# A change to a kernel

A Trainium2 kernel in raw Bass. Each change is traced through the code before it is run; then its result is given, and at the end why.

## The inputs

The reference program's inputs, by name, type and shape:

~~~text
x: float32 [2, 512, 256]
ctx_1024: float32 [2, 1024, 256]
L0_xattn_Wq: float32 [16, 256, 16]
L0_xattn_bq: float32 [16, 16]
L0_xattn_Wk: float32 [16, 256, 16]
L0_xattn_bk: float32 [16, 16]
L0_xattn_Wv: float32 [16, 256, 16]
L0_xattn_bv: float32 [16, 16]
L0_xattn_Wo: float32 [256, 256]
L0_xattn_bo: float32 [256]
L0_ffn_router_w: float32 [8, 256]
L0_ffn_w_fc: float32 [8, 256, 1024]
L0_ffn_b_fc: float32 [8, 1024]
L0_ffn_w_proj: float32 [8, 1024, 256]
L0_ffn_b_proj: float32 [8, 256]
~~~

## The kernel

This version passes the check below.

~~~python
from contextlib import ExitStack
import numpy as np
import concourse.bass as bass
from concourse import mybir
F32 = mybir.dt.float32
BF16 = mybir.dt.bfloat16
U32 = mybir.dt.uint32
I32 = mybir.dt.int32
ALU = mybir.AluOpType
ACT = mybir.ActivationFunctionType
AX_X = mybir.AxisListType.X
P = 128
BANK = 512
EPS = 1e-5
PART_PAIRS = [(0, 0), (0, 1), (0, 2), (1, 0), (1, 1), (2, 0)]
class Lane:
    def __init__(self, sem):
        self.sem = sem
        self.count = 0
        self.program = []
        self.passed = {}
    def do(self, fn):
        self.program.append(fn)
    def done(self, fn):
        self.count += 1
        self.program.append(lambda e: fn(e).then_inc(self.sem, 1))
        return (self.sem, self.count)
    def dma(self, fn, sem):
        sem.count += 16
        self.program.append(lambda e: fn(e).then_inc(sem.sem, 16))
        return (sem.sem, sem.count)
    def wait(self, *tokens):
        for sem, value in tokens:
            if self.passed.get(id(sem), 0) < value:
                self.passed[id(sem)] = value
                self.program.append(lambda e, s=sem, v=value: e.wait_ge(s, v))
    def step(self, fn):
        token = self.done(fn)
        self.wait(token)
        return token
    def emit(self, engine):
        for fn in self.program:
            fn(engine)
class DmaCount:
    def __init__(self, sem):
        self.sem = sem
        self.count = 0
def xattn_moe_block(nc, x, ctx_t, wq, bq, wk, bk, wv, bv, wo, bo, router_t, w1, w_proj, b_proj, out):
    N, E = x.shape
    T = ctx_t.shape[1]
    B = 2
    S, TB = N // B, T // B
    H, D = 16, 16
    NE, HID, _ = w_proj.shape
    EC = E // P
    NT = N // P
    TT = T // P
    ST = S // P
    KT = TB // P
    HG = 4
    NG = H // HG
    HPM = P // D
    NPART = 3
    STACK = D * len(PART_PAIRS)
    HC = HID // P
    SCALE = 1.0 / np.sqrt(D)
    TOKEN = E + NE
    ROW = TOKEN + 8
    TOP = 2
    SLOTS = TOP * N // P + NE - 1
    ctx = ExitStack()
    with ctx:
        def sb(name, shape, dt=F32):
            return ctx.enter_context(nc.sbuf_tensor(name, shape, dt))
        def sem(name):
            return ctx.enter_context(nc.semaphore(name))
        x_sb = sb("x_sb", [P, NT, E])
        xn = sb("xn", [P, NT, ROW])
        xT = sb("xT", [P, EC, N])
        ctx_p = sb("ctx_p", [P, EC * T])
        ctxT = ctx_p[:, :].rearrange("p (c t) -> p c t", c=EC)
        prob = ctx_p[:, :].rearrange("p (r h s) -> p r h s", r=2, h=HG)
        wq_sb, wk_sb, wv_sb, wo_sb = (sb(n, [P, EC, E]) for n in ("wq_sb", "wk_sb", "wv_sb", "wo_sb"))
        bq_sb, bk_sb = sb("bq_sb", [P, EC]), sb("bk_sb", [P, EC])
        bv_sb, bo_sb = sb("bv_sb", [P, E]), sb("bo_sb", [P, E])
        k_stack = sb("k_stack", [P, B, H, TB], BF16)
        q_stack = sb("q_stack", [P, H, N], BF16)
        v_ones = sb("v_ones", [P, TT, H, 2 * D])
        parts = sb("parts", [P, 2, NPART, 1024], BF16)
        rest = sb("rest", [P, 2, 1024])
        ident = sb("ident", [P, P])
        ident_b = sb("ident_b", [P, P], BF16)
        eps_sb = sb("eps_sb", [P, 1])
        stats = sb("stats", [P, NT, 6])
        mv = sb("mv", [P, NT, 2])
        rstd = sb("rstd", [P, NT])
        mx_half = sb("mx_half", [P, 2, HG * ST, 2])
        neg_f = sb("neg_f", [P, 2, HG * ST])
        neg_p = sb("neg_p", [P, ST, NPART, HG], BF16)
        negT = sb("negT", [NPART * HG, 2, S], BF16)
        oT = rest[:, 1, 0:S]
        rsum = sb("rsum", [P, ST * HG])
        keys = k_stack[:, :, :, :].rearrange("p b h t -> p (b h t)").bitcast(F32)
        w_pr_sb = keys[:, 0:NE * HC * E]
        W1 = EC * HID + HC
        vflat = v_ones[:, :, :, :].rearrange("p t h d -> p (t h d)")
        W1_BUFS = vflat.shape[1] // W1
        w1_sb = [vflat[:, r * W1:(r + 1) * W1] for r in range(W1_BUFS)]
        qflat = q_stack[:, :, :].rearrange("p h t -> p (h t)").bitcast(F32)
        X_BUFS = 3
        sizes = [ROW] * X_BUFS + [E] * 2 + [HC * P] * 2 + [E] * 2
        starts = [sum(sizes[:n]) for n in range(len(sizes))]
        assert starts[-1] + sizes[-1] <= qflat.shape[1]
        pieces = [qflat[:, a:a + n] for a, n in zip(starts, sizes)]
        row_sb, pieces = pieces[:X_BUFS], pieces[X_BUFS:]
        rowT = [v.rearrange("p (c t) -> p c t", c=EC) for v in pieces[0:2]]
        hidT = [v.rearrange("p (c t) -> p c t", c=HC) for v in pieces[2:4]]
        y_sb = pieces[4:6]
        b_pr_sb = sb("b_pr_sb", [NE, E])
        spare = parts[:, :, :, :].rearrange("p r a t -> p (r a t)").bitcast(F32)
        used = 0
        def late(shape, dt=F32):
            nonlocal used
            n = int(np.prod(shape[1:]))
            view = spare[:, used:used + n]
            used += n
            view = view if dt == F32 else view.bitcast(dt)
            axes = "abcd"[:len(shape) - 1]
            return view.rearrange(f"p ({' '.join(axes)}) -> p {' '.join(axes)}", **dict(zip(axes, shape[1:])))
        router_sb = sb("router_sb", [P, EC, NE])
        logit = late([P, NT, NE])
        gate = late([P, NT, NE])
        red = late([P, NT])
        top8 = late([P, NT, 8])
        idx8 = late([P, NT, 8], U32)
        idxf = late([P, NT, 2])
        iota_e = late([P, NE])
        hot = late([P, 2, NT, NE])
        chosen = late([P, NT, NE])
        before = late([P, NT + 1, NE])
        place = late([P, NT, NE])
        picked = late([P, NT, NE])
        slot_f = late([P, TOP, NT])
        slot = late([P, TOP, NT], U32)
        count = late([P, NE])
        first = late([P, NE])
        region = late([P, NE])
        sel = late([P, SLOTS, NE])
        row_f = late([P, SLOTS])
        row0 = late([P, SLOTS], I32)
        multiples = late([P, NE, NT])
        over = late([P, NE, NT])
        tiles = late([P, NE])
        ends = late([P, NE])
        upto = late([P, NE, NE])
        upto_t = late([P, NE, NE])
        number = late([P, SLOTS, NE])
        passed = late([P, SLOTS, NE + 1])
        mine = late([P, SLOTS, NE])
        expert_f = late([P, SLOTS])
        expert = late([P, SLOTS], I32)
        earlier = sb("earlier", [P, P])
        ones = sb("ones", [P, P])
        blank = late([P, ROW])
        token_i = late([P, NT + 1], I32)
        wt = sb("wt", [P, X_BUFS, NE])
        weight = sb("weight", [P, X_BUFS])
        token_u = sb("token_u", [P, X_BUFS], U32)
        combT = rest[0:NE, 0, :]
        ps = ctx.enter_context(nc.psum_tensor("ps", [P, 8, BANK], F32))
        ST_BANKS, MAX_BANKS, O_BANK, MISC = (0, 1, 2), (3, 4, 5), 6, 7
        pe, dve, act, pool, sp = (Lane(sem("s_" + n)) for n in ("pe", "dve", "act", "pool", "sp"))
        def dsem(name):
            return DmaCount(sem(name))
        d_x, d_wk, d_wq, d_wv, d_misc, d_out = (dsem(n) for n in ("d_x", "d_wk", "d_wq", "d_wv", "d_misc", "d_out"))
        d_blank, d_pr, d_sent, d_y0, d_add = (dsem(n) for n in ("d_blank", "d_pr", "d_sent", "d_y0", "d_add"))
        d_w1 = [dsem(f"d_w1_{r}") for r in range(W1_BUFS)]
        d_row = [dsem(f"d_row{r}") for r in range(X_BUFS)]
        d_ctx = [dsem(f"d_ctx{b}") for b in range(B)]
        cv = ctx_t.rearrange("(c p) t -> p c t", p=P)
        def w2(w):
            return w.rearrange("(c p) n -> p c n", p=P)
        got_wk = [sp.dma(lambda e: e.dma_start(wk_sb[:, :, :], w2(wk)), d_wk),
                  sp.dma(lambda e: e.dma_start(bk_sb[:, :], bk), d_wk)][-1]
        got_ctx = [sp.dma(lambda e: e.dma_start(ctxT[:, :, 0:TB], cv[:, :, 0:TB]), d_ctx[0])]
        got_x = act.dma(lambda e: e.dma_start(x_sb[:, :, :], x.rearrange("(i p) e -> p i e", p=P)), d_x)
        got_wq = [act.dma(lambda e: e.dma_start(wq_sb[:, :, :], w2(wq)), d_wq),
                  act.dma(lambda e: e.dma_start(bq_sb[:, :], bq), d_wq)][-1]
        got_ctx.append(sp.dma(lambda e: e.dma_start(ctxT[:, :, TB:T], cv[:, :, TB:T]), d_ctx[1]))
        got_wv = sp.dma(lambda e: e.dma_start(wv_sb[:, :, :], w2(wv)), d_wv)
        for dst, src in ((wo_sb[:, :, :], w2(wo)),
                         (bv_sb[:, :], bv.partition_broadcast(P)), (bo_sb[:, :], bo.partition_broadcast(P)),
                         (router_sb[:, :, :], w2(router_t)), (b_pr_sb[:, :], b_proj)):
            got_misc = sp.dma(lambda e, d=dst, s=src: e.dma_start(d, s), d_misc)
        pool.step(lambda e: e.memset(eps_sb[:, :], EPS))
        for m in (ident, ident_b):
            pool.step(lambda e, m=m: e.memset(m[:, :], 0.0))
            made_ident = pool.step(lambda e, m=m: e.affine_select(
                out=m[:, :], in_=m[:, :], compare_op=ALU.not_equal, fill=1.0, base=0,
                pattern=[[-1, P]], channel_multiplier=1))
        pair_of_ones = float(np.array([0x3F803F80], np.uint32).view(np.float32)[0])
        made_key_ones = pool.step(lambda e: e.memset(
            k_stack[STACK:STACK + NPART, :, :, :].rearrange("p b h t -> p (b h t)").bitcast(F32), pair_of_ones))
        made_v_ones = pool.step(lambda e: e.memset(v_ones[:, :, :, D:2 * D], 1.0))
        free = {bank: [] for bank in range(8)}
        def batch_tiles(b):
            return range(b * ST, (b + 1) * ST)
        def statistics(b, src, ready):
            for i in batch_tiles(b):
                dve.wait(*ready[i])
                dve.step(lambda e, i=i: e.bn_stats(stats[:, i, :], src[:, i, :]))
                last = dve.done(lambda e, i=i: e.bn_aggr(mv[:, i, :], stats[:, i, :]))
            act.wait(last, made_ident)
            rs = rstd[:, b * ST:(b + 1) * ST]
            std = act.done(lambda e: e.activation(rs, mv[:, b * ST:(b + 1) * ST, 1], ACT.Sqrt, bias=eps_sb[:, :]))
            dve.wait(std)
            dve.step(lambda e: e.reciprocal(rs, rs))
        def layernorm(b, src, ready):
            statistics(b, src, ready)
            return {i: dve.done(lambda e, i=i: e.tensor_scalar(
                xn[:, i, 0:E], src[:, i, :], mv[:, i, 0:1], rstd[:, i:i + 1], ALU.subtract, ALU.mult))
                for i in batch_tiles(b)}
        def transpose_half(b, c, ready, bank, eng):
            pe.wait(*free[bank], made_ident)
            for j, i in enumerate(batch_tiles(b)):
                pe.wait(ready[i])
                last = pe.done(lambda e, j=j, i=i: e.transpose(
                    ps[:, bank, j * P:(j + 1) * P], xn[:, i, c * P:(c + 1) * P], ident[:, :]))
            eng.wait(last)
            dst = xT[:, c, b * S:(b + 1) * S]
            if eng is act:
                t = act.done(lambda e: e.activation(dst, ps[:, bank, :], ACT.Copy))
            else:
                t = dve.done(lambda e: e.tensor_copy(dst, ps[:, bank, :]))
            free[bank] = [t]
            return t
        d_parts = [dsem("d_parts0"), dsem("d_parts1")]
        d_stack = [dsem(f"d_stack{n}") for n in range(EC * (B + 1))]
        part_rows = [nc.dram_tensor(f"part_rows{n}", [NPART, P, 1024], BF16, kind="Internal").ap()
                     for n in range(EC * (B + 1))]
        parts_read = [None, None]
        blocks = 0
        def project(w, bias, src, cols, m, ready, banks, stack, third):
            nonlocal blocks
            slot = blocks
            r = slot % 2
            blocks += 1
            pe.wait(*ready)
            for n in range(2):
                pe.wait(*free[banks[n]])
                for c in range(EC):
                    last = pe.done(lambda e, n=n, c=c: e.matmul(
                        ps[:, banks[n], :], w[:, c, m * P:(m + 1) * P],
                        src[:, c, cols + n * BANK:cols + (n + 1) * BANK], start=c == 0, stop=c == EC - 1))
                if n == 0:
                    yield
            block = ps[:, banks[0]:banks[0] + 2, :].rearrange("p a b -> p (a b)")
            act.wait(last)
            if parts_read[r]:
                act.wait(parts_read[r])
            p1 = act.done(lambda e: e.activation(parts[:, r, 0, :], block, ACT.Identity, bias=bias[:, m:m + 1]))
            dve.wait(p1)
            left = dve.done(lambda e: e.scalar_tensor_tensor(
                rest[:, r, :], block, bias[:, m:m + 1], parts[:, r, 0, :], ALU.add, ALU.subtract))
            free[banks[0]] = free[banks[1]] = [left]
            act.wait(left)
            p2 = act.done(lambda e: e.activation(parts[:, r, 1, :], rest[:, r, :], ACT.Copy))
            third.wait(p2)
            if third is pool:
                third.wait(left)
            p3 = third.step(lambda e: e.tensor_tensor(
                parts[:, r, 2, :], rest[:, r, :], parts[:, r, 1, :], ALU.subtract))
            sp.wait(p1, p2, p3)
            kept = sp.dma(lambda e: e.dma_start(
                part_rows[slot].rearrange("a (d h) t -> (d h) a t", d=D), parts[:, r, :, :]), d_parts[r])
            parts_read[r] = kept
            sp.wait(kept)
            stack(part_rows[slot].rearrange("a (d h) t -> (a d) h t", d=D), m, d_stack[slot])
            yield
        k_ready, q_ready = {}, {}
        def fill(dst, src, first, m, done):
            return sp.dma(lambda e: e.dma_start(
                dst[first:first + src.shape[0], m * HPM:(m + 1) * HPM, :], src), done)
        def k_block(b, m, banks, third):
            def stack(src, m, done):
                for at, n in ((0, 3), (3, 2), (5, 1)):
                    k_ready[b, m] = fill(k_stack[:, b, :, :], src[0:D * n], D * at, m, done)
            return project(wk_sb, bk_sb, ctxT, b * TB, m, [got_wk, got_ctx[b]], banks, stack, third)
        def q_block(m, banks, third):
            def stack(src, m, done):
                for g, (part, _) in enumerate(PART_PAIRS):
                    q_ready[m] = fill(q_stack, src[D * part:D * (part + 1)], D * g, m, done)
            return project(wq_sb, bq_sb, xT, 0, m, [got_wq] + xT_made, banks, stack, third)
        def v_tile(t, bank):
            pe.wait(got_wv, *free[bank])
            for c in range(EC):
                last = pe.done(lambda e, c=c: e.matmul(
                    ps[:, bank, 0:E], ctxT[:, c, t * P:(t + 1) * P], wv_sb[:, c, :], start=c == 0, stop=c == EC - 1))
            act.wait(last)
            v_made[t] = act.done(lambda e: e.activation(
                v_ones[:, t, :, 0:D], ps[:, bank, 0:E].rearrange("p (h d) -> p h d", h=H), ACT.Copy))
            free[bank] = [v_made[t]]
        v_made = {}
        act.wait(got_wk)
        for _ in k_block(0, 0, (0, 1), dve):
            pass
        normed = {}
        for b in range(B):
            normed.update(layernorm(b, x_sb, [[got_x]] * NT))
        xT_made = [transpose_half(b, c, normed, 3 + 2 * c + b if c == 0 else 5 + b, act if c else dve)
                   for b in range(B) for c in range(EC)]
        act.wait(got_wq)
        for _ in q_block(0, (0, 1), dve):
            pass
        def filler():
            for part in (k_block(0, 1, (0, 1), pool), q_block(1, (6, 7), pool)):
                for _ in part:
                    yield 3
            for t in range(TT // 2):
                v_tile(t, 2)
                yield 1 + t % 2
            for part in (k_block(1, 0, (0, 1), pool), k_block(1, 1, (6, 7), pool)):
                for _ in part:
                    yield 3
            for t in range(TT // 2, TT):
                v_tile(t, 2)
                yield 1 + t % 2
        groups = B * NG
        units = [(g, hh, i, n) for g in range(groups) for hh in range(HG) for i in range(ST) for n in range(TB // BANK)]
        per_group = len(units) // groups
        per_step = per_group // KT
        LEAD = per_group + per_group // 2
        emitted = 0
        neg_made, negT_ready = {}, {}
        d_neg = [dsem("d_neg0"), dsem("d_neg1")]
        def heads(g):
            return [HG * (g % NG) + hh for hh in range(HG)]
        def max_unit():
            nonlocal emitted
            g, hh, i, n = units[emitted]
            b, h = g // NG, heads(g)[hh]
            bank = MAX_BANKS[emitted % len(MAX_BANKS)]
            pe.wait(k_ready[b, h // HPM], q_ready[h // HPM], *free[bank])
            q0 = b * S + i * P
            made = pe.done(lambda e: e.matmul(ps[:, bank, :], q_stack[0:STACK, h, q0:q0 + P],
                                              k_stack[0:STACK, b, h, n * BANK:(n + 1) * BANK], start=True, stop=True))
            dve.wait(made)
            t = dve.done(lambda e: e.tensor_reduce(mx_half[:, g % 2, hh * ST + i, n:n + 1], ps[:, bank, :],
                                                   AX_X, ALU.max))
            free[bank] = [t]
            emitted += 1
            if emitted % per_group == 0:
                negate(g, t)
        def negate(g, last_max):
            r = g % 2
            nf = neg_f[:, r, :]
            dve.wait(last_max)
            dve.step(lambda e: e.tensor_reduce(nf, mx_half[:, r, :, :], AX_X, ALU.max, negate=True))
            if g >= 1:
                dve.wait(neg_transposed[g - 1])
            for part in range(NPART):
                view = neg_p[:, :, part, :].rearrange("p i h -> p h i")
                src = nf.rearrange("p (h i) -> p h i", h=HG)
                t = dve.step(lambda e, v=view, s=src: e.tensor_copy(v, s))
                if part < NPART - 1:
                    dve.step(lambda e, v=view, s=src: e.tensor_tensor(s, s, v, ALU.subtract))
            neg_made[g] = t
        neg_transposed = {}
        def spread_max(g):
            r = g % 2
            bankT = ps[0:NPART * HG, MISC, 0:S // 2].bitcast(BF16)
            pe.wait(neg_made[g], made_ident, *free[MISC])
            for i in range(ST):
                t = pe.done(lambda e, i=i: e.transpose(
                    bankT[:, i * P:(i + 1) * P], neg_p[:, i, :, :].rearrange("p a h -> p (a h)"), ident_b[:, :]))
            neg_transposed[g] = t
            act.wait(t)
            if g >= 2:
                act.wait(negT_ready[g - 2])
            moved = act.done(lambda e: e.activation(negT[:, r, :], bankT, ACT.Copy))
            free[MISC] = [moved]
            sp.wait(moved)
            b = g // NG
            for hh, h in enumerate(heads(g)):
                negT_ready[g] = sp.dma(lambda e, hh=hh, h=h: e.dma_start(
                    q_stack[STACK:STACK + NPART, h, b * S:(b + 1) * S], negT[hh:NPART * HG:HG, r, :]), d_neg[r])
        exp_done = {}
        pv_done = {}
        turn = 0
        def score_head(step, hh):
            nonlocal turn
            g, j = step // KT, step % KT
            b, h = g // NG, heads(g)[hh]
            bank = ST_BANKS[turn % len(ST_BANKS)]
            turn += 1
            pe.wait(made_key_ones, negT_ready[g], *free[bank])
            made = pe.done(lambda e: e.matmul(
                ps[:, bank, :], k_stack[0:STACK + NPART, b, h, j * P:(j + 1) * P],
                q_stack[0:STACK + NPART, h, b * S:(b + 1) * S], start=True, stop=True))
            act.wait(made)
            if step >= 2:
                act.wait(pv_done[step - 2])
            t = act.done(lambda e: e.activation(
                prob[:, step % 2, hh, :], ps[:, bank, :], ACT.Exp, scale=float(SCALE)))
            free[bank] = [t]
            exp_done[step] = t
        def weighted_values(step):
            g, j = step // KT, step % KT
            b = g // NG
            pe.wait(v_made[b * KT + j], made_v_ones, exp_done[step])
            if j == 0:
                pe.wait(*free[O_BANK])
            for hh, h in enumerate(heads(g)):
                t = pe.done(lambda e, hh=hh, h=h: e.matmul(
                    ps[2 * D * hh:2 * D * (hh + 1), O_BANK, :], v_ones[:, b * KT + j, h, :],
                    prob[:, step % 2, hh, :], start=j == 0, stop=j == KT - 1))
            pv_done[step] = t
            if j == KT - 1:
                act.wait(t)
                if g >= 1:
                    act.wait(oT_read[g - 1])
                o_moved[g] = act.done(lambda e: e.activation(oT, ps[:, O_BANK, :], ACT.Copy))
                free[O_BANK] = [o_moved[g]]
        oT_read, o_moved, attn_made = {}, {}, {}
        def normalise(g):
            b = g // NG
            pe.wait(o_moved[g], *free[MISC])
            for i in range(ST):
                t = pe.done(lambda e, i=i: e.transpose(
                    ps[:, MISC, i * P:(i + 1) * P], oT[:, i * P:(i + 1) * P], ident[:, :]))
            oT_read[g] = t
            rows = ps[:, MISC, :].rearrange("p (i h d) -> p i h d", i=ST, h=HG)
            h0 = HG * (g % NG) * D
            dst = xn[:, b * ST:(b + 1) * ST, h0:h0 + HG * D].rearrange("p i (h d) -> p i h d", h=HG)
            rs = rsum[:, :].rearrange("p (i h) -> p i h", i=ST)
            dve.wait(t)
            dve.step(lambda e: e.reciprocal(rs, rows[:, :, :, D]))
            for i in range(ST):
                a = dve.done(lambda e, i=i: e.tensor_tensor(
                    dst[:, i, :, :], rows[:, i, :, 0:D],
                    rs[:, i, :].unsqueeze(2).to_broadcast([P, HG, D]), ALU.mult))
            attn_made[g] = a
            free[MISC] = [a]
        x1_made, h2_made, y_made = {}, {}, {}
        sent = None
        y_rows = out.rearrange("(i p) e -> i p e", p=P)
        def experts_of(b, t):
            return t[:, b * ST:(b + 1) * ST]
        def spread(t, n=NE):
            return t.unsqueeze(2).to_broadcast([P, ST, n])
        def after_attention(b, banks):
            nonlocal sent, y_kept
            tiles_b = slice(b * ST, (b + 1) * ST)
            turned = [None, None]
            pool.wait(got_misc, attn_made[(b + 1) * NG - 1])
            attn_bv = {i: pool.step(lambda e, i=i: e.tensor_tensor(xn[:, i, 0:E], xn[:, i, 0:E], bv_sb[:, :], ALU.add))
                       for i in batch_tiles(b)}
            yield
            for c in range(EC):
                turned[c] = transpose_half(b, c, attn_bv, banks[c % len(banks)], act)
                yield
            for n in range(ST // 2):
                bank = banks[n % len(banks)]
                pe.wait(*free[bank], *turned)
                for a in range(2):
                    i = b * ST + 2 * n + a
                    for c in range(EC):
                        last = pe.done(lambda e, i=i, a=a, c=c, bank=bank: e.matmul(
                            ps[:, bank, a * E:(a + 1) * E], xT[:, c, i * P:(i + 1) * P], wo_sb[:, c, :],
                            start=c == 0, stop=c == EC - 1))
                i = b * ST + 2 * n
                dve.wait(last, x_bo)
                t = dve.done(lambda e, i=i, bank=bank: e.tensor_tensor(
                    x_sb[:, i:i + 2, :], ps[:, bank, :].rearrange("p (a e) -> p a e", a=2), x_sb[:, i:i + 2, :], ALU.add))
                free[bank] = [t]
                x1_made[i] = x1_made[i + 1] = t
                yield
            statistics(b, x_sb, {i: [x1_made[i]] for i in batch_tiles(b)})
            yield
            for i in batch_tiles(b):
                h2_made[i] = dve.done(lambda e, i=i: e.tensor_scalar(
                    xn[:, i, 0:E], x_sb[:, i, :], mv[:, i, 0:1], rstd[:, i:i + 1], ALU.subtract, ALU.mult))
            yield
            for c in range(EC):
                turned[c] = transpose_half(b, c, h2_made, banks[c % len(banks)], act)
                yield
            bank = banks[0]
            pe.wait(*turned, *free[bank], got_misc)
            for i in range(ST):
                for c in range(EC):
                    last = pe.done(lambda e, i=i, c=c, bank=bank: e.matmul(
                        ps[:, bank, i * NE:(i + 1) * NE], xT[:, c, (b * ST + i) * P:(b * ST + i + 1) * P],
                        router_sb[:, c, :], start=c == 0, stop=c == EC - 1))
            lg = ps[:, bank, 0:ST * NE].rearrange("p (i e) -> p i e", i=ST)
            lb, gb, rb = logit[:, tiles_b, :], gate[:, tiles_b, :], red[:, tiles_b]
            dve.wait(last, made_consts)
            dve.step(lambda e: e.tensor_reduce(rb, lg, AX_X, ALU.max))
            t = dve.done(lambda e: e.tensor_tensor(lb, lg, spread(rb), ALU.subtract))
            free[bank] = [t]
            act.wait(t)
            t = act.done(lambda e: e.activation(gb, lb, ACT.Exp))
            yield
            dve.wait(t)
            dve.step(lambda e: e.tensor_reduce(rb, gb, AX_X, ALU.add))
            dve.step(lambda e: e.reciprocal(rb, rb))
            dve.step(lambda e: e.tensor_tensor(gb, gb, spread(rb), ALU.mult))
            for i in batch_tiles(b):
                t = dve.done(lambda e, i=i: e.max(top8[:, i, :], gate[:, i, :]))
            dve.wait(t)
            for i in batch_tiles(b):
                t = dve.done(lambda e, i=i: e.max_index(idx8[:, i, :], top8[:, i, :], gate[:, i, :]))
            dve.wait(t)
            dve.done(lambda e: e.tensor_tensor(rb, top8[:, tiles_b, 0], top8[:, tiles_b, 1], ALU.add))
            dve.step(lambda e: e.tensor_copy(idxf[:, tiles_b, :], idx8[:, tiles_b, 0:2]))
            yield
            for a in range(TOP):
                t = dve.done(lambda e, a=a: e.tensor_tensor(
                    hot[:, a, tiles_b, :], iota_e[:, :].unsqueeze(1).to_broadcast([P, ST, NE]),
                    spread(idxf[:, tiles_b, a]), ALU.is_equal))
            dve.wait(t)
            chose = dve.done(lambda e: e.tensor_tensor(
                chosen[:, tiles_b, :], hot[:, 0, tiles_b, :], hot[:, 1, tiles_b, :], ALU.add))
            bank = banks[-1]
            pe.wait(chose, made_consts, *free[bank])
            flat = chosen[:, tiles_b, :].rearrange("p i e -> p (i e)")
            pe.done(lambda e, bank=bank: e.matmul(ps[:, bank, 0:ST * NE], earlier[:, :], flat, start=True, stop=True))
            ranked = pe.done(lambda e, bank=bank: e.matmul(
                ps[:, bank, ST * NE:2 * ST * NE], ones[:, :], flat, start=True, stop=True))
            dve.step(lambda e: e.reciprocal(rb, rb))
            dve.step(lambda e: e.tensor_tensor(top8[:, tiles_b, 0:2], top8[:, tiles_b, 0:2], spread(rb, 2), ALU.mult))
            rank = ps[:, bank, 0:ST * NE].rearrange("p (i e) -> p i e", i=ST)
            total = ps[:, bank, ST * NE:2 * ST * NE].rearrange("p (i e) -> p i e", i=ST)
            dve.wait(ranked)
            for n, i in enumerate(batch_tiles(b)):
                dve.step(lambda e, i=i, n=n: e.tensor_tensor(
                    before[:, i + 1, :], before[:, i, :], total[:, n, :], ALU.add))
            dve.step(lambda e: e.tensor_tensor(place[:, tiles_b, :], before[:, tiles_b, :], rank, ALU.add))
            free[bank] = [dve.step(lambda e: e.tensor_tensor(
                place[:, tiles_b, :], place[:, tiles_b, :], region[:, :].unsqueeze(1).to_broadcast([P, ST, NE]), ALU.add))]
            for a in range(TOP):
                dve.step(lambda e, a=a: e.tensor_tensor(
                    picked[:, tiles_b, :], place[:, tiles_b, :], hot[:, a, tiles_b, :], ALU.mult))
                dve.step(lambda e, a=a: e.tensor_reduce(slot_f[:, a, tiles_b], picked[:, tiles_b, :], AX_X, ALU.add))
            slots_known = dve.done(lambda e: e.tensor_copy(slot[:, :, tiles_b], slot_f[:, :, tiles_b]))
            for a in range(TOP):
                t = dve.done(lambda e, a=a: e.tensor_tensor(
                    hot[:, a, tiles_b, :], hot[:, a, tiles_b, :], spread(top8[:, tiles_b, a]), ALU.mult))
            dve.done(lambda e: e.memset(xn[:, tiles_b, TOKEN + 1:ROW], 0.0))
            dve.wait(t)
            dve.done(lambda e: e.tensor_copy(xn[:, tiles_b, TOKEN:TOKEN + 1], token_i[:, tiles_b].unsqueeze(2)))
            comb_made = dve.done(lambda e: e.tensor_tensor(
                xn[:, tiles_b, E:TOKEN], hot[:, 0, tiles_b, :], hot[:, 1, tiles_b, :], ALU.add))
            pool.wait(comb_made, slots_known, blanked)
            for i in batch_tiles(b):
                for a in range(TOP):
                    sent = pool.dma(lambda e, i=i, a=a: e.indirect_dma_start(
                        out=rows_dram, out_offset=bass.IndirectOffsetOnAxis(ap=slot[:, a, i:i + 1], axis=0),
                        in_=xn[:, i, :], in_offset=None), d_sent)
            if b == B - 1:
                find_tiles()
            yield
            bank = banks[0]
            pe.wait(comb_made, *free[bank])
            for n, i in enumerate(batch_tiles(b)):
                last = pe.done(lambda e, n=n, i=i, bank=bank: e.transpose(
                    ps[0:NE, bank, n * P:(n + 1) * P], xn[:, i, E:TOKEN], ident[:, :]))
            act.wait(last)
            combT_made = act.done(lambda e, bank=bank: e.activation(
                combT[:, b * S:(b + 1) * S], ps[0:NE, bank, :], ACT.Copy))
            free[bank] = [combT_made]
            yield
            for n in range(ST // 2):
                bank = banks[(1 + n) % len(banks)]
                pe.wait(combT_made, *free[bank])
                for a in range(2):
                    i = b * ST + 2 * n + a
                    last = pe.done(lambda e, i=i, a=a, bank=bank: e.matmul(
                        ps[:, bank, a * E:(a + 1) * E], combT[:, i * P:(i + 1) * P], b_pr_sb[:, :],
                        start=True, stop=True))
                i = b * ST + 2 * n
                dve.wait(last)
                t = dve.done(lambda e, i=i, bank=bank: e.tensor_tensor(
                    x_sb[:, i:i + 2, :], ps[:, bank, :].rearrange("p (a e) -> p a e", a=2), x_sb[:, i:i + 2, :], ALU.add))
                free[bank] = [t]
                act.wait(t)
                for i in (i, i + 1):
                    y_kept = act.dma(lambda e, i=i: e.dma_start(y_rows[i], x_sb[:, i, :]), d_y0)
                yield
        def find_tiles():
            nonlocal expert_known, tiles_known
            wide = [P, SLOTS, NE]
            dve.step(lambda e: e.tensor_tensor(over[:, :, :], before[:, NT, :].unsqueeze(2).to_broadcast([P, NE, NT]),
                                               multiples[:, :, :], ALU.is_gt))
            dve.step(lambda e: e.tensor_reduce(tiles[:, :], over[:, :, :], AX_X, ALU.add))
            dve.step(lambda e: e.tensor_tensor(upto_t[:, :, :], upto[:, :, :],
                                               tiles[:, :].unsqueeze(1).to_broadcast([P, NE, NE]), ALU.mult))
            dve.step(lambda e: e.tensor_reduce(ends[:, :], upto_t[:, :, :], AX_X, ALU.add))
            dve.step(lambda e: e.tensor_tensor(passed[:, :, 1:NE + 1], number[:, :, :],
                                               ends[:, :].unsqueeze(1).to_broadcast(wide), ALU.is_ge))
            dve.step(lambda e: e.tensor_reduce(expert_f[:, :], passed[:, :, 1:NE + 1], AX_X, ALU.add))
            dve.step(lambda e: e.tensor_scalar(expert_f[:, :], expert_f[:, :], float(NE - 1), None, ALU.min))
            expert_known = dve.done(lambda e: e.tensor_copy(expert[:, :], expert_f[:, :]))
            dve.done(lambda e: e.tensor_tensor(mine[:, :, :], passed[:, :, 0:NE], passed[:, :, 1:NE + 1], ALU.subtract))
            dve.step(lambda e: e.tensor_tensor(first[:, :], ends[:, :], tiles[:, :], ALU.subtract))
            dve.step(lambda e: e.tensor_tensor(sel[:, :, :], mine[:, :, :],
                                               first[:, :].unsqueeze(1).to_broadcast(wide), ALU.mult))
            dve.step(lambda e: e.tensor_reduce(row_f[:, :], sel[:, :, :], AX_X, ALU.add))
            dve.step(lambda e: e.tensor_tensor(row_f[:, :], number[:, :, 0], row_f[:, :], ALU.subtract))
            dve.step(lambda e: e.tensor_scalar(row_f[:, :], row_f[:, :], float(NT - 1), float(P), ALU.min, ALU.mult))
            tiles_known = dve.step(lambda e: e.scalar_tensor_tensor(
                row0[:, :], expert_f[:, :], float(N), row_f[:, :], ALU.mult, ALU.add))
        expert_known = tiles_known = y_kept = None
        for behind in filler():
            for _ in range(behind):
                if emitted < LEAD:
                    max_unit()
                    if emitted == per_group + 8:
                        spread_max(0)
        assert emitted == LEAD
        pool.wait(*k_ready.values(), *q_ready.values())
        for k in range(NE):
            pool.step(lambda e, k=k: e.memset(iota_e[:, k:k + 1], float(k)))
            pool.step(lambda e, k=k: e.memset(region[:, k:k + 1], float(k * N)))
        for k in range(NT):
            pool.step(lambda e, k=k: e.memset(multiples[:, :, k:k + 1], float(P * k)))
        for j in range(SLOTS):
            pool.step(lambda e, j=j: e.memset(number[:, j, :], float(j)))
        for m in (upto, earlier, ones):
            pool.step(lambda e, m=m: e.memset(m[:, :], 1.0))
        pool.step(lambda e: e.affine_select(out=upto[:, :, :], in_=upto[:, :, :], compare_op=ALU.is_ge, fill=0.0,
                                            base=0, pattern=[[1, NE], [-1, NE]], channel_multiplier=0))
        pool.step(lambda e: e.affine_select(out=earlier[:, :], in_=earlier[:, :], compare_op=ALU.is_ge, fill=0.0,
                                            base=-1, pattern=[[1, P]], channel_multiplier=-1))
        pool.step(lambda e: e.memset(before[:, 0, :], 0.0))
        pool.step(lambda e: e.memset(passed[:, :, 0:1], 1.0))
        pool.step(lambda e: e.memset(blank[:, :], 0.0))
        pool.step(lambda e: e.iota(token_i[:, :], pattern=[[P, NT + 1]], base=0, channel_multiplier=1))
        made_consts = pool.step(lambda e: e.tensor_copy(blank[:, TOKEN:TOKEN + 1], token_i[:, NT:NT + 1]))
        rows_dram = nc.dram_tensor("rows_dram", [NE * N, ROW], F32, kind="Internal").ap()
        pool.dma(lambda e: e.dma_start(
            rows_dram.rearrange("(j p) n -> p j n", p=P),
            blank[:, :].unsqueeze(1).to_broadcast([P, NE * NT, ROW])), d_blank)
        blanked = pool.dma(lambda e: e.dma_start(y_rows[NT], blank[:, 0:E]), d_blank)
        pool.wait(got_misc, *normed.values())
        for i in range(NT):
            x_bo = pool.step(lambda e, i=i: e.tensor_tensor(x_sb[:, i, :], x_sb[:, i, :], bo_sb[:, :], ALU.add))
        later = iter(())
        for step in range(groups * KT):
            g, j = step // KT, step % KT
            for hh in range(HG):
                score_head(step, hh)
                if emitted < len(units):
                    max_unit()
                if hh == 1 and step >= 1:
                    weighted_values(step - 1)
            if j == 2 and g >= 1:
                normalise(g - 1)
            elif j == 5 and g + 1 < groups:
                spread_max(g + 1)
            else:
                next(later, None)
            if step == NG * KT + 2:
                later = after_attention(0, (MISC,))
        weighted_values(groups * KT - 1)
        normalise(groups - 1)
        for _ in later:
            pass
        pr = w_proj.rearrange("x (c p) n -> x p c n", p=P)
        for b in range(B):
            sp.wait(pv_done[(b + 1) * NG * KT - 1])
            for x_ in range(b * NE // B, (b + 1) * NE // B):
                w_pr_got = sp.dma(lambda e, x_=x_: e.dma_start(
                    w_pr_sb[:, x_ * HC * E:(x_ + 1) * HC * E].rearrange("p (c n) -> p c n", c=HC), pr[x_]), d_pr)
        for _ in after_attention(1, (0, 1, 2, 3)):
            pass
        turned, w1_used, rows_used, hid_used, y_sent = {}, {}, {}, {}, {}
        w1_got, row_got = {}, {}
        attention_free = [pv_done[groups * KT - 1], exp_done[groups * KT - 1]]
        sp.wait(expert_known, tiles_known, *attention_free)
        def fetch_first_layer(j):
            r = j % W1_BUFS
            if j >= W1_BUFS:
                sp.wait(w1_used[j - W1_BUFS])
            def start(e):
                which = e.value_load(expert[0:1, j:j + 1], min_val=0, max_val=NE - 1)
                return e.dma_start(w1_sb[r], w1[bass.ds(which, 1), :, :].rearrange("a p n -> p (a n)"))
            w1_got[j] = sp.dma(start, d_w1[r])
        def fetch_rows(j):
            x_ = j % X_BUFS
            sp.wait(sent)
            if j >= X_BUFS:
                sp.wait(*rows_used[j - X_BUFS])
            def start(e):
                at = e.value_load(row0[0:1, j:j + 1], min_val=0, max_val=(NE * NT - 1) * P)
                return e.dma_start(row_sb[x_], rows_dram[bass.ds(at, P), :])
            row_got[j] = sp.dma(start, d_row[x_])
        def turn_rows(j):
            x_, a = j % X_BUFS, j % 2
            tb = 6 + a
            pe.wait(row_got[j], *free[tb])
            for c in range(EC):
                t = pe.done(lambda e, c=c: e.transpose(
                    ps[:, tb, c * P:(c + 1) * P], row_sb[x_][:, c * P:(c + 1) * P], ident[:, :]))
            dve.wait(t)
            if j >= 2:
                dve.wait(w1_used[j - 2])
            turned[j] = dve.done(lambda e: e.tensor_copy(
                rowT[a], ps[:, tb, 0:E].rearrange("p (c t) -> p c t", c=EC)))
            free[tb] = [turned[j]]
            dve.wait(row_got[j])
            dve.step(lambda e: e.tensor_tensor(wt[:, x_, :], row_sb[x_][:, E:TOKEN], mine[:, j, :], ALU.mult))
            dve.step(lambda e: e.tensor_reduce(weight[:, x_:x_ + 1], wt[:, x_, :], AX_X, ALU.add))
            if j >= X_BUFS:
                dve.wait(y_sent[j - X_BUFS])
            numbered = dve.done(lambda e: e.tensor_copy(token_u[:, x_:x_ + 1], row_sb[x_][:, TOKEN:TOKEN + 1]))
            rows_used[j] = [t, numbered]
        def first_layer(j):
            r, a = j % W1_BUFS, j % 2
            pe.wait(turned[j], w1_got[j])
            w1v = w1_sb[r][:, 0:EC * HID].rearrange("p (c h) -> p c h", c=EC)
            if j >= 2:
                act.wait(hid_used[j - 2])
            for n in range(2):
                bank = 2 * a + n
                pe.wait(*free[bank])
                for q in range(HC // 2):
                    c2 = n * (HC // 2) + q
                    for c in range(EC):
                        last = pe.done(lambda e, q=q, c2=c2, c=c, bank=bank: e.matmul(
                            ps[:, bank, q * P:(q + 1) * P], w1v[:, c, c2 * P:(c2 + 1) * P], rowT[a][:, c, :],
                            start=c == 0, stop=c == EC - 1))
                act.wait(last)
                for q in range(HC // 2):
                    c2 = n * (HC // 2) + q
                    t = act.done(lambda e, q=q, c2=c2, bank=bank: e.activation(
                        hidT[a][:, c2, :], ps[:, bank, q * P:(q + 1) * P], ACT.Gelu_apprx_tanh,
                        bias=w1_sb[r][:, EC * HID + c2:EC * HID + c2 + 1]))
                free[bank] = [t]
            w1_used[j] = t
            return t
        def second_layer(j, made):
            a = j % 2
            bank = 4 + a
            pe.wait(made, w_pr_got, *free[bank])
            here = {}
            pe.do(lambda e: here.update(which=e.value_load(expert[0:1, j:j + 1], min_val=0, max_val=NE - 1)))
            for c2 in range(HC):
                last = pe.done(lambda e, c2=c2: e.matmul(
                    ps[:, bank, 0:E], hidT[a][:, c2, :],
                    w_pr_sb[:, bass.ds(here["which"] * (HC * E) + c2 * E, E)], start=c2 == 0, stop=c2 == HC - 1))
            hid_used[j] = last
            dve.wait(last)
            if j >= 2:
                dve.wait(y_sent[j - 2])
            scaled = dve.done(lambda e: e.tensor_scalar(
                y_sb[a], ps[:, bank, 0:E], weight[:, j % X_BUFS:j % X_BUFS + 1], None, ALU.mult))
            free[bank] = [scaled]
            pool.wait(scaled, y_kept, blanked)
            if j >= 1:
                pool.wait(y_sent[j - 1])
            y_sent[j] = pool.dma(lambda e: e.indirect_dma_start(
                out=out, out_offset=bass.IndirectOffsetOnAxis(ap=token_u[:, j % X_BUFS:j % X_BUFS + 1], axis=0),
                in_=y_sb[a], in_offset=None, compute_op=ALU.add), d_add)
        hid_made = {}
        pe.wait(expert_known)
        for j in range(W1_BUFS):
            fetch_first_layer(j)
        for j in range(2):
            fetch_rows(j)
        turn_rows(0)
        for j in range(SLOTS):
            hid_made[j] = first_layer(j)
            if j + W1_BUFS < SLOTS:
                fetch_first_layer(j + W1_BUFS)
            if j + 1 < SLOTS:
                turn_rows(j + 1)
            if j >= 1:
                second_layer(j - 1, hid_made[j - 1])
            if j + 2 < SLOTS:
                fetch_rows(j + 2)
        second_layer(SLOTS - 1, hid_made[SLOTS - 1])
        pool.wait(y_sent[SLOTS - 1])
        sp.wait(y_kept, blanked, y_sent[SLOTS - 1])
        block = ctx.enter_context(nc.Block())
        block.sync(lambda e: sp.emit(e))
        block.gpsimd(lambda e: pool.emit(e))
        block.scalar(lambda e: act.emit(e))
        block.vector(lambda e: dve.emit(e))
        block.tensor(lambda e: pe.emit(e))
def kernel(x, ctx_1024, L0_xattn_Wq, L0_xattn_bq, L0_xattn_Wk, L0_xattn_bk, L0_xattn_Wv, L0_xattn_bv,
           L0_xattn_Wo, L0_xattn_bo, L0_ffn_router_w, L0_ffn_w_fc, L0_ffn_b_fc, L0_ffn_w_proj, L0_ffn_b_proj):
    import concourse.bacc as bacc
    from concourse.bass_utils import run_bass_kernel_spmd
    def columns(w):
        w = np.asarray(w)
        return w.transpose(1, 0, 2).reshape(w.shape[1], -1)
    x = np.asarray(x)
    w_fc, b_fc = np.asarray(L0_ffn_w_fc), np.asarray(L0_ffn_b_fc)
    n_exp, n_feat, n_hid = w_fc.shape
    w1 = np.concatenate([
        w_fc.reshape(n_exp, n_feat // P, P, n_hid).transpose(0, 2, 1, 3).reshape(n_exp, P, -1),
        b_fc.reshape(n_exp, -1, P).transpose(0, 2, 1)], axis=2)
    def by_dim(w):
        w = np.asarray(w)
        return w.reshape(2, 8, -1, w.shape[-1]).transpose(2, 0, 3, 1)
    arrays = {
        "x": x.reshape(-1, x.shape[-1]),
        "ctx_t": np.asarray(ctx_1024).reshape(-1, x.shape[-1]).T,
        "wq": by_dim(L0_xattn_Wq).reshape(x.shape[-1], -1), "bq": by_dim(L0_xattn_bq).reshape(2, P).T,
        "wk": by_dim(L0_xattn_Wk).reshape(x.shape[-1], -1), "bk": by_dim(L0_xattn_bk).reshape(2, P).T,
        "wv": columns(L0_xattn_Wv), "bv": np.asarray(L0_xattn_bv).reshape(-1),
        "wo": np.asarray(L0_xattn_Wo), "bo": np.asarray(L0_xattn_bo),
        "router_t": np.asarray(L0_ffn_router_w).T,
        "w1": w1,
        "w_proj": np.asarray(L0_ffn_w_proj), "b_proj": np.asarray(L0_ffn_b_proj),
    }
    arrays = {f"in_{k}": np.ascontiguousarray(v) for k, v in arrays.items()}
    nc = bacc.Bacc("TRN2", target_bir_lowering=False, num_devices=1)
    ins = [nc.dram_tensor(k, v.shape, mybir.dt.from_np(v.dtype), kind="ExternalInput").ap() for k, v in arrays.items()]
    tokens, features = arrays["in_x"].shape
    out = nc.dram_tensor("out_y", (tokens + P, features), F32, kind="ExternalOutput").ap()
    xattn_moe_block(nc, *ins, out)
    r = run_bass_kernel_spmd(nc, [arrays], core_ids=[0])
    return r.results[0]["out_y"][:tokens].reshape(x.shape)
~~~

## The check

Each version is built for the chip and then run in the instruction-level simulator with its race detector on. The run must end, and the outputs must be finite and agree with the reference within bounds. A version can fail by a data race, a semaphore race, a deadlock, NaN or inf, wrong values, a read of memory that it has not written, or a refusal by the build. The simulator fills memory that was never written with NaN and refuses most reads of bytes that still belong to an earlier tile. The race detector takes semaphore waits and drains, with what follows from them, as order. Queue order serves between TensorE's matmuls and transposes, except in the row-tile case below; on another engine it does not order a compute instruction's write after an earlier compute instruction's read, whatever the distance. It also counts as data races, when nothing orders them, two engines on one PSUM bank and 32-partition quadrant, reads included; two matmuls from different row tiles of one tiling mode into one bank and quadrant; and two Pool instructions in which different Q7 cores both read or both write the same 16 partitions, the cores being counted from each operand's start partition. A wait on an engine's compute instruction covers its earlier compute instructions. Most reads of SBUF or PSUM bytes last written under another tensor's name are refused, padding included.

## Change 1, to the kernel above

~~~diff
--- before.py
+++ after.py
@@ -91,6 +91,7 @@
         ident = sb("ident", [P, P])
         ident_b = sb("ident_b", [P, P], BF16)
         eps_sb = sb("eps_sb", [P, 1])
+        unused = sb("unused", [P, 1])
         stats = sb("stats", [P, NT, 6])
         mv = sb("mv", [P, NT, 2])
         rstd = sb("rstd", [P, NT])
@@ -180,12 +181,12 @@
         cv = ctx_t.rearrange("(c p) t -> p c t", p=P)
         def w2(w):
             return w.rearrange("(c p) n -> p c n", p=P)
-        got_wk = [sp.dma(lambda e: e.dma_start(wk_sb[:, :, :], w2(wk)), d_wk),
-                  sp.dma(lambda e: e.dma_start(bk_sb[:, :], bk), d_wk)][-1]
-        got_ctx = [sp.dma(lambda e: e.dma_start(ctxT[:, :, 0:TB], cv[:, :, 0:TB]), d_ctx[0])]
-        got_x = act.dma(lambda e: e.dma_start(x_sb[:, :, :], x.rearrange("(i p) e -> p i e", p=P)), d_x)
-        got_wq = [act.dma(lambda e: e.dma_start(wq_sb[:, :, :], w2(wq)), d_wq),
-                  act.dma(lambda e: e.dma_start(bq_sb[:, :], bq), d_wq)][-1]
+        got_x = sp.dma(lambda e: e.dma_start(x_sb[:, :, :], x.rearrange("(i p) e -> p i e", p=P)), d_x)
+        got_wk = [act.dma(lambda e: e.dma_start(wk_sb[:, :, :], w2(wk)), d_wk),
+                  act.dma(lambda e: e.dma_start(bk_sb[:, :], bk), d_wk)][-1]
+        got_ctx = [act.dma(lambda e: e.dma_start(ctxT[:, :, 0:TB], cv[:, :, 0:TB]), d_ctx[0])]
+        got_wq = [sp.dma(lambda e: e.dma_start(wq_sb[:, :, :], w2(wq)), d_wq),
+                  sp.dma(lambda e: e.dma_start(bq_sb[:, :], bq), d_wq)][-1]
         got_ctx.append(sp.dma(lambda e: e.dma_start(ctxT[:, :, TB:T], cv[:, :, TB:T]), d_ctx[1]))
         got_wv = sp.dma(lambda e: e.dma_start(wv_sb[:, :, :], w2(wv)), d_wv)
         for dst, src in ((wo_sb[:, :, :], w2(wo)),
@@ -205,6 +206,9 @@
         free = {bank: [] for bank in range(8)}
         def batch_tiles(b):
             return range(b * ST, (b + 1) * ST)
+        def preload(func):
+            act.wait(made_ident)
+            act.do(lambda e: e.activation(unused[:, :], eps_sb[:, :], func))
         def statistics(b, src, ready):
             for i in batch_tiles(b):
                 dve.wait(*ready[i])
@@ -301,35 +305,37 @@
                 v_ones[:, t, :, 0:D], ps[:, bank, 0:E].rearrange("p (h d) -> p h d", h=H), ACT.Copy))
             free[bank] = [v_made[t]]
         v_made = {}
+        preload(ACT.Sqrt)
+        normed = {}
+        for b in range(B):
+            normed.update(layernorm(b, x_sb, [[got_x]] * NT))
         act.wait(got_wk)
         for _ in k_block(0, 0, (0, 1), dve):
             pass
-        normed = {}
-        for b in range(B):
-            normed.update(layernorm(b, x_sb, [[got_x]] * NT))
         xT_made = [transpose_half(b, c, normed, 3 + 2 * c + b if c == 0 else 5 + b, act if c else dve)
                    for b in range(B) for c in range(EC)]
         act.wait(got_wq)
         for _ in q_block(0, (0, 1), dve):
             pass
         def filler():
-            for part in (k_block(0, 1, (0, 1), pool), q_block(1, (6, 7), pool)):
-                for _ in part:
-                    yield 3
+            for _ in k_block(0, 1, (0, 1), pool):
+                pass
             for t in range(TT // 2):
                 v_tile(t, 2)
-                yield 1 + t % 2
+            yield 0
+            for _ in q_block(1, (6, 7), pool):
+                yield 5
             for part in (k_block(1, 0, (0, 1), pool), k_block(1, 1, (6, 7), pool)):
                 for _ in part:
-                    yield 3
+                    yield 4
             for t in range(TT // 2, TT):
                 v_tile(t, 2)
-                yield 1 + t % 2
+                yield 2
         groups = B * NG
         units = [(g, hh, i, n) for g in range(groups) for hh in range(HG) for i in range(ST) for n in range(TB // BANK)]
         per_group = len(units) // groups
         per_step = per_group // KT
-        LEAD = per_group + per_group // 2
+        LEAD = per_group + per_group // 4
         emitted = 0
         neg_made, negT_ready = {}, {}
         d_neg = [dsem("d_neg0"), dsem("d_neg1")]
@@ -379,10 +385,10 @@
                 act.wait(negT_ready[g - 2])
             moved = act.done(lambda e: e.activation(negT[:, r, :], bankT, ACT.Copy))
             free[MISC] = [moved]
-            sp.wait(moved)
+            act.wait(moved)
             b = g // NG
             for hh, h in enumerate(heads(g)):
-                negT_ready[g] = sp.dma(lambda e, hh=hh, h=h: e.dma_start(
+                negT_ready[g] = act.dma(lambda e, hh=hh, h=h: e.dma_start(
                     q_stack[STACK:STACK + NPART, h, b * S:(b + 1) * S], negT[hh:NPART * HG:HG, r, :]), d_neg[r])
         exp_done = {}
         pv_done = {}
@@ -391,7 +397,8 @@
             nonlocal turn
             g, j = step // KT, step % KT
             b, h = g // NG, heads(g)[hh]
-            bank = ST_BANKS[turn % len(ST_BANKS)]
+            banks = ST_BANKS if emitted < len(units) else ST_BANKS + MAX_BANKS
+            bank = banks[turn % len(banks)]
             turn += 1
             pe.wait(made_key_ones, negT_ready[g], *free[bank])
             made = pe.done(lambda e: e.matmul(
@@ -475,7 +482,9 @@
                 free[bank] = [t]
                 x1_made[i] = x1_made[i + 1] = t
                 yield
+            preload(ACT.Sqrt)
             statistics(b, x_sb, {i: [x1_made[i]] for i in batch_tiles(b)})
+            preload(ACT.Exp)
             yield
             for i in batch_tiles(b):
                 h2_made[i] = dve.done(lambda e, i=i: e.tensor_scalar(
@@ -499,6 +508,8 @@
             free[bank] = [t]
             act.wait(t)
             t = act.done(lambda e: e.activation(gb, lb, ACT.Exp))
+            if b == B - 1:
+                preload(ACT.Gelu_apprx_tanh)
             yield
             dve.wait(t)
             dve.step(lambda e: e.tensor_reduce(rb, gb, AX_X, ALU.add))
@@ -614,7 +625,7 @@
             for _ in range(behind):
                 if emitted < LEAD:
                     max_unit()
-                    if emitted == per_group + 8:
+                    if emitted == per_group + 4:
                         spread_max(0)
         assert emitted == LEAD
         pool.wait(*k_ready.values(), *q_ready.values())
@@ -637,13 +648,16 @@
         pool.step(lambda e: e.iota(token_i[:, :], pattern=[[P, NT + 1]], base=0, channel_multiplier=1))
         made_consts = pool.step(lambda e: e.tensor_copy(blank[:, TOKEN:TOKEN + 1], token_i[:, NT:NT + 1]))
         rows_dram = nc.dram_tensor("rows_dram", [NE * N, ROW], F32, kind="Internal").ap()
-        pool.dma(lambda e: e.dma_start(
-            rows_dram.rearrange("(j p) n -> p j n", p=P),
-            blank[:, :].unsqueeze(1).to_broadcast([P, NE * NT, ROW])), d_blank)
-        blanked = pool.dma(lambda e: e.dma_start(y_rows[NT], blank[:, 0:E]), d_blank)
+        pool.dma(lambda e: e.dma_start(y_rows[NT], blank[:, 0:E]), d_blank)
+        blank_rows = rows_dram.rearrange("(n j p) r -> n p j r", p=P, j=NT // 4)
         pool.wait(got_misc, *normed.values())
         for i in range(NT):
             x_bo = pool.step(lambda e, i=i: e.tensor_tensor(x_sb[:, i, :], x_sb[:, i, :], bo_sb[:, :], ALU.add))
+        def lay_blanks(n):
+            nonlocal blanked
+            blanked = pool.dma(lambda e: e.dma_start(
+                blank_rows[n], blank[:, :].unsqueeze(1).to_broadcast([P, NT // 4, ROW])), d_blank)
+        blanked = None
         later = iter(())
         for step in range(groups * KT):
             g, j = step // KT, step % KT
@@ -655,10 +669,13 @@
                     weighted_values(step - 1)
             if j == 2 and g >= 1:
                 normalise(g - 1)
-            elif j == 5 and g + 1 < groups:
+            elif j == 6 and g + 1 < groups:
                 spread_max(g + 1)
             else:
                 next(later, None)
+            if 1 <= step < NG * KT + 1:
+                pool.wait(pv_done[step - 1])
+                lay_blanks(step - 1)
             if step == NG * KT + 2:
                 later = after_attention(0, (MISC,))
         weighted_values(groups * KT - 1)
@@ -763,10 +780,11 @@
                 in_=y_sb[a], in_offset=None, compute_op=ALU.add), d_add)
         hid_made = {}
         pe.wait(expert_known)
-        for j in range(W1_BUFS):
-            fetch_first_layer(j)
+        fetch_first_layer(0)
         for j in range(2):
             fetch_rows(j)
+        for j in range(1, W1_BUFS):
+            fetch_first_layer(j)
         turn_rows(0)
         for j in range(SLOTS):
             hid_made[j] = first_layer(j)
~~~

### Trace

1. Hunks, in order.
 - `unused`: a new SBUF [P,1] tensor.
 - Input DMAs swap queues: `x`, `wq`, `bq` go to sp; `wk`, `bk` and ctx batch 0 go to act. The semaphores stay the same.
 - `preload(func)`: an ACT activation from `eps_sb` to `unused`, with no increment.
 - Layernorm moves before `k_block(0,0)`.
 - `filler` is reordered and its yields change; LEAD becomes 40; `spread_max(0)` runs at `emitted == 36`.
 - The `negT` to `q_stack` DMAs (`d_neg`) move from sp to act, and `sp.wait(moved)` goes.
 - Scores use banks 0-5 once the max units are exhausted.
 - Preloads are added inside `after_attention`.
 - Blanking of `rows_dram` is split into pieces, each behind `pv_done`; `spread_max` moves to j==6.
 - The final weight and row fetches are reordered.

2. Shapes. H=16 and HG=4 give NG=4. One full bank per half gives S=512, and 1024-wide projections give N=1024 and TB=1024. So NT=8, ST=4, KT=8, TT=16, EC=2, 8 groups, 64 steps, 32 units per group and 256 units in all.

3. Input DMAs. Each token keeps its own semaphore. `got_wk` is waited by PE and act, `got_x` by dve. `d_ctx[0]` is fed by act alone and `d_ctx[1]` by sp alone, so no count mixes two queues. PE has waited `got_ctx[1]` in `k_block(1,0)` before v tiles 8-15. This holds.

4. `preload`. Does it read `eps_sb` before the memset? `act.wait(made_ident)` covers the earlier pool step. `unused` is never read. The Sqrt and Exp preloads around `statistics` both write `unused`, and no wait covers the first. They are two writes on one in-order ACT queue; the Trainium skill calls the ScalarE queue strict FIFO but does not say that this serves as completion order. This stays a small open risk.

5. Filler. `k_block(0,1)` and v tiles 0-7 yield 0, `q_block(1)` 5+5, the two batch 1 blocks 4 × 4 = 16, and v tiles 8-15 8 × 2 = 16. The sum is 42, capped at LEAD=40, so the assert holds. Group 0 ends at 32 and `neg_made[0]` exists before 36. The first 40 units use heads 0-4, so `k_ready[0,0]` and `q_ready[0]` exist. The slots run k00=0, q0=1, k01=2, q1=3, k10=4, k11=5, so parity 1 is used last by k11.

6. Max units in the loop. After step s, emitted is 40+4(s+1). Group g+1 is complete after step 8g+5 and `spread_max(g+1)` runs at 8g+6. Example: g=0 gives 64 after step 5; g=6 gives 256 after step 53, and the spread is at 54. `negate(g+1)` finds `neg_transposed[g]` set. No missing key arises.

7. Score banks. From step 54 `banks` is (0..5). PE waits `*free[bank]`; for 3, 4, 5 that is the last dve reduction. Later users of these banks wait `free` too. Closed.

8. Blanks. `NT // 4` = 2 tiles per piece, and steps 1..32 lay n=0..31, which is 64 tiles. That is the whole of `rows_dram` for NE=8. Is NE 8? `w_pr_sb` must fit the 16384 fp32 columns of `keys`, and `e.max` fills eight values from NE; 8 fits. `pv_done[step - 1]` is set at hh==1 of the same step. `blanked` is last assigned at step 32 and `after_attention` starts after step 34, so its wait needs the full `d_blank` total. The broadcast shape [P,2,ROW] matches the destination.

9. Moved negT DMAs. `act.wait(moved)` guards the read of `negT`, and `act.wait(negT_ready[g - 2])` guards its reuse. What else did issue from sp carry? sp executes `sp.wait(p1, p2, p3)` and `sp.wait(kept)` for every projection. Formerly `spread_max(0)` was traced after k11 (40 units: 12+12+12, then v tiles), so its DMA was issued after sp had seen the k11 `p3`, and a PE wait on `negT_ready[0]` inherited that. Now act issues it, and act never waits on the k11 `p3`.

10. Who relied on it? `oT = rest[:, 1, 0:S]` shares bytes with `rest[:, r, :]` at r=1. Block k11 is slot 5, r=1, third=pool: `p3 = third.step(... rest[:, r, :], parts[:, r, 1, :] ...)` is a Pool read of `rest[:, 1, :]`. The next writer is `o_moved[0]`, the ACT copy into `oT`, in `weighted_values(7)`, called at step 8. Its only wait is `act.wait(t)` on PE, since `g >= 1` is false.

11. Does PE know the k11 `p3` by then? PE's waits up to that point are:
 - `free` of 6 and 7: `left`, a dve token taken before `p3`;
 - `made_key_ones` and `made_v_ones`, early pool tokens;
 - `v_made`, `exp_done` and `negT_ready`, all from act;
 - `k_ready[b, h // HPM]` and `q_ready`, from sp.

 At step 8, hh=1, emitted is at most 40+32+2=74. Units from 64 wait `k_ready[0,1]` and `q_ready[1]`, whose fills are issued after slots 2 and 3 only. `k_ready[1,*]` is first waited at unit 128, about step 22. So sp's slot 5 knowledge does not reach PE.

12. Other routes. dve first waits pool at `x_bo` or `made_consts`, in `after_attention`, after step 34. act waits `parts_read[1]` for slot 3 in block k11, not for slot 5. `pool.wait(pv_done[...])` puts pool behind PE, the wrong direction. So the Pool read of `rest[:,1,0:512]` and the ACT write of the same bytes have no order. In time the read is probably long over, so values would be right, but a detector that follows semaphores finds no path.

13. Remaining places. `combT` in `rest[:,0]` is written after step 34, when `k_ready[1,0]` has been waited by PE, so slot 4's `p3` is covered. The late tensors over `parts` are guarded by `pool.wait(*k_ready.values(), *q_ready.values())`. In the final fetches each weight buffer has its own semaphore, and the order on sp changes no wait.

14. Weighing. No deadlock, shape fault or unwritten read shows. The fault present on every schedule is the lost order between the k11 Pool subtraction reading `rest[:, 1, :]` and the first `oT` copy, formerly carried by the sp-issued `negT` DMA. The double write of `unused` comes later and is less certain. A data race is forecast.

Verdict before the run: it fails with a data race (chance of passing: 14 in 100).

### Result

The version failed with a data race.

~~~text
RaceCondition: Single-core race (core 0)
WRITE(rest) without proper synchronization with prior op READ(rest) which is Pool instruction #16, but this WRITE is only synchronized with Pool instructions through #14.
Prior Instruction I-871 :  PL TensorTensor wait:S[s_dve]>=58 out=[dt.bfloat16@parts_set+5120:[[6144, 128], [1, 1024]]] in=[dt.float32@rest_set+1024:[[2048, 128], [1, 1024]], dt.bfloat16@parts_set+4096:[[6144, 128], [1, 1024]]] op=AluOpType.subtract  update:S[s_pool]++1
Current Instruction I-1420 : ACT Activation wait:S[s_pe]>=220 out=[dt.float32@rest_set+1024:[[2048, 128], [1, 512]]] in=[dt.float32@ps_set+3072:[[4096, 128], [1, 512]], 0, 1, 0] func=ActivationFunctionType.Copy  update:S[s_act]++1
~~~

## Trying a fix

Steps 9 to 12 found this. Pool #16 (I-871, `s_dve>=58`) is k11's `p3` reading `rest[:, 1, :]`; I-1420 is the first `oT` copy, synchronized only through #14. `parts_read[1]`, issued after that `p3`, supplies the order. Step 4's `unused` rewrites need completion too.

~~~diff
--- before.py
+++ after.py
@@ -209,5 +209,5 @@
         def preload(func):
             act.wait(made_ident)
-            act.do(lambda e: e.activation(unused[:, :], eps_sb[:, :], func))
+            act.step(lambda e: e.activation(unused[:, :], eps_sb[:, :], func))
         def statistics(b, src, ready):
             for i in batch_tiles(b):
@@ -427,4 +427,5 @@
                 if g >= 1:
                     act.wait(oT_read[g - 1])
+                act.wait(parts_read[1])
                 o_moved[g] = act.done(lambda e: e.activation(oT, ps[:, O_BANK, :], ACT.Copy))
                 free[O_BANK] = [o_moved[g]]
~~~

The `sp` lane issues slot 5's DMA only after waiting for its `p3`, so ACT's wait for all 48 counts of `d_parts[1]` orders the Pool read before `oT`. Nothing in that chain needs this copy, so no deadlock follows. `act.step` adds one count per preload, tracked by `Lane`, and orders the writes of `unused`. Another order formerly carried by `sp` may still be missing, but the other uses of `rest` and `parts` have waits. Chance of passing: 87 in 100.

The patched version passed the check.

The run confirms that the race is gone and no hidden one shows; the patched version was not run on a chip. It cures the fault. Waiting for `parts_read[1]` also covers slot 5's DMA, slightly more than the Pool read needs; waiting on `p3` itself would be tighter. `act.step` also makes ACT wait for each preload to complete. No run tested either hunk alone, so whether `unused` needed its mend is unproven.

## Why change 1 failed

The deciding rule is the check's: only semaphore waits and drains, with what follows from them, order two engines. The Trainium skill's architecture page agrees that engines run in parallel, and that unsynchronised access to one memory is a real hazard.

Before the change, PE's wait on the `negT` DMAs handed on what sp had already waited for. A chip has the same gap in its waits; whether the long distance hides it there was not run.

The trace in hindsight. Steps 9 to 12 decided it: they hold on the `oT` alias, the slot 5 Pool read, the order lost with the sp-issued DMA, and the lack of another route.

Step 4's doubt, two `preload` writes to `unused` with no wait between them, is not named by the message. The patched version has `act.step` there, so it no longer has that gap; whether the gap alone would fail was not run. Step 8 inferred NE=8, and the verdict did not rest on it. Step 12's remark that values would be right was a guess. Step 11's list of PE waits is not complete: among others it leaves out `neg_made` and the reductions' tokens in `free` of banks 3 to 5. Those come from dve, which by then has waited for nothing that follows the k11 `p3`, so the step's conclusion stands.

To carry over. When a DMA moves to another issuing engine, list every wait the old engine had already passed, and check each later access that relied on that inherited order, those through an alias included, as here the first write of `oT` in `rest`.
